# A change to a kernel

A Trainium2 kernel in raw Bass. Each change is traced through the code before it is run; then its result is given, and at the end why.

## The inputs

From the reference program:

~~~python
kernel_name = 'mk_recurrent_d2_jaxref_r8_dbd1b8'
~~~

The reference program's inputs, by name, type and shape:

~~~text
L0_attn_hidden_states: float32 [8, 256, 256]
L0_attn_wq: float32 [256, 256]
L0_attn_bq: float32 [256]
L0_attn_wk: float32 [256, 256]
L0_attn_bk: float32 [256]
L0_attn_wv: float32 [256, 256]
L0_attn_bv: float32 [256]
L0_attn_wo: float32 [256, 256]
L0_attn_bo: float32 [256]
L0_ffn_Wr: float32 [8, 256]
L0_ffn_Wg: float32 [8, 176, 256]
L0_ffn_Wu: float32 [8, 176, 256]
L0_ffn_Wd: float32 [8, 256, 176]
L0_ffn_Wsg: float32 [352, 256]
L0_ffn_Wsu: float32 [352, 256]
L0_ffn_Wsd: float32 [256, 352]
L1_attn_Wq: float32 [2048, 256]
L1_attn_Wk: float32 [2048, 256]
L1_attn_Wv: float32 [2048, 256]
L1_attn_Wg: float32 [2048, 256]
L1_attn_Wo: float32 [256, 2048]
L1_attn_Ws1: float32 [16, 256]
L1_attn_Ws2: float32 [1024, 16]
L1_attn_bs2: float32 [1024]
L1_attn_g_norm_weight: float32 [128]
L1_ffn_rg_w: float32 [16, 256]
L1_ffn_ru_w: float32 [16, 256]
L1_ffn_extra_scale: float32 [16]
L1_ffn_extra_bias: float32 [16]
L1_ffn_Wg: float32 [16, 176, 256]
L1_ffn_Wu: float32 [16, 176, 256]
L1_ffn_Wd: float32 [16, 256, 176]
L1_ffn_Sg: float32 [352, 256]
L1_ffn_Su: float32 [352, 256]
L1_ffn_Sd: float32 [256, 352]
~~~

## The kernel

This version passes the check below. Parts that the changes do not touch are left out, as marked.

~~~python
from contextlib import ExitStack
import numpy as np
import concourse.bass as bass
from concourse import mybir
F32 = mybir.dt.float32
BF16 = mybir.dt.bfloat16
F32R = mybir.dt.float32r
ALU = mybir.AluOpType
ACT = mybir.ActivationFunctionType
AX = mybir.AxisListType
P = 128
BATCH, SEQ, D = 8, 256, 256
TOK = BATCH * SEQ
KC = D // P
TILES = TOK // P
CH = 512
TURNS = TOK // CH
# ... lines 18 to 25 left out
BLK = 3 * P
# ... lines 27 to 31 left out
PROJ = 2 * KC
# ... lines 33 to 35 left out
E1, F1, K1, FS1 = 16, 176, 4, 352
# ... lines 37 to 42 left out
PAIR1 = NH1 // 2
RG = 32
RS = 3 * RG
GUW = 2 * F0
EW = KC * GUW + 2 * D
FS_CHUNKS = -(-FS0 // P)
SW = 2 * KC * FS0 + FS_CHUNKS * D
NB0 = TOK * K0 // P + E0 - 1
NB1 = TOK * K1 // P + E1 - 1
BEHIND = 6
LATE = TILES - BEHIND + 1
# ... lines 54 to 59 stand in the diff
W0F = W0Q + 4 * KC * D
W1O = NH1 * HW
WCOLS = W1O + NH1 * D
W0V = W1O
W0S = W0F
assert W0V + HPQ * CT * D <= WCOLS and W0F + E0 * EW <= (NH1 - 2) * HW and E1 * EW <= WCOLS
# ... lines 66 to 68 left out
    def __init__(self, sem, per, base=0):
        self.sem, self.per, self.base = sem, per, base
    def at(self, turn, n):
        return turn * self.per + (self.base + n)
def build(nc, A, out, phases=3):
    with ExitStack() as ctx:
        def sb(name, shape, dt=F32):
            return ctx.enter_context(nc.sbuf_tensor(name, shape, dt))
# ... lines 77 to 80 left out
        ps = ctx.enter_context(nc.psum_tensor("ps", [P, 8, 512], F32))
        x_res = sb("x_res", [P, TILES, D])
        weights = sb("weights", [P, WCOLS])
        ident = sb("ident", [P, P])
        causal_b, ident_b = sb("causal_b", [P, 2 * P], BF16), sb("ident_b", [P, P], BF16)
        earlier_b, ones_b = sb("earlier_b", [P, P], BF16), sb("ones_b", [P, P], BF16)
        out_bias = sb("out_bias", [P, D])
        block_row, first_row = sb("block_row", [P, NB1]), sb("first_row", [P, E1])
        cols = sb("cols", [P, 16])
        bqs = sb("bqs", [P, KC])
        router0 = sb("router0", [P, KC, E0])
        lower0 = sb("lower0", [P, E0 * E0])
        lower1 = sb("lower1", [P, E1 * E1])
        router1 = sb("router1", [P, KC, 2 * E1])
        expert_rows = sb("expert_rows", [P, 2, E1])
        minus_half = sb("minus_half", [P, 64])
        rope = sb("rope", [P, 3, SEQ])
        keep_a = sb("keep_a", [P, BLK])
        keep_w = sb("keep_w", [P, BLK])
        causal = weights[:, W0S + NH1 * M:W0S + NH1 * M + P]
        s1w = sb("s1w", [P, KC, RS])
# ... lines 102 to 107 stand in the diff
            pass
        work = sb("work", [P, LEFT])
        S_AT = LEFT - KC * TOK
        room = {"attention": S_AT, "blocks": S_AT, "stay": S_AT, "slots": S_AT, "experts": S_AT, "route1": LEFT}
        used = {"attention": 0, "blocks": 0, "stay": 0, "slots": SPLIT1, "experts": 0, "route1": S_AT}
        def carve(loop, *shape, parts=P, dt=F32):
            n = int(np.prod(shape))
            words = n if dt is not BF16 else (n + 1) // 2
            at = used[loop]
            used[loop] += words
            assert used[loop] <= room[loop], (loop, used[loop], room[loop])
            ap = work[0:parts, at:at + words]
            if dt is not F32:
                ap = ap.bitcast(dt)[:, 0:n]
            if len(shape) == 1:
                return ap
            names = "abcd"[:len(shape)]
            return ap.rearrange(f"p ({' '.join(names)}) -> p {' '.join(names)}",
                                **dict(zip(names, shape)))
        G_NORM = cols[:, 8:9]
        BQ, BK, BV, BO = (cols[:, 2 * i:2 * i + 2] for i in range(4))
        x_first, x_loaded, w0_loaded = sem("x_first"), sem("x_loaded"), sem("w0_loaded")
# ... lines 130 to 133 left out
        def part(at, *shape):
            n = int(np.prod(shape))
# ... lines 136 to 141 left out
        class Norm:
# ... lines 143 to 186 left out
            def pe_turn(self, pe, t, kc, banks=None):
                if kc == 0:
                    pe.wait_ge(self.xn_ready.sem, self.xn_ready.at(t, self.T))
                for c in range(self.T):
                    last = pe.transpose((banks or self.banks)[kc][:, c * P:(c + 1) * P], self.xn_of(t, c)[:, kc * P:(kc + 1) * P], ident[:, :])
# ... lines 192 to 195 left out
            def act_copy(self, act, t, kc, banks=None):
                act.wait_ge(self.xn_turned.sem, self.xn_turned.at(t, KC if self.shared and not banks else kc + 1))
                act.copy(self.xT[:, kc, :], (banks or self.banks)[kc]).then_inc(self.xT_ready.sem, 1)
# ... lines 199 to 216 left out
        xb = carve("blocks", RINGX, D)
        yb = carve("blocks", RINGY, D)
# ... lines 219 to 228 left out
        S = work[:, S_AT:LEFT].rearrange("p (c d) -> p c d", c=TILES)
# ... lines 230 to 252 left out
        class Route:
            def __init__(self, name, experts, top, blocks, words, lower, loop, keep, before=None):
                self.E, self.top, self.NB, self.words, self.lower = experts, top, blocks, words, lower
                def signal(what, done):
                    return Count(before.signals[what].sem, 0, done) if before else Count(sem("route_" + what), 0)
                names = "shifted", "exp_done", "mask_ready", "ranked", "rank_read", "slots_ready", "blocks_ready", "scattered"
                self.signals = {n: signal(n, 16 * TILES * K0 if n == "scattered" else 1) for n in names}
                (self.shifted, self.exp_done, self.mask_ready, self.ranked, self.rank_read, self.slots_ready,
                 self.blocks_ready, self.scattered) = self.signals.values()
                self.step_sem, self.steps = (before.step_sem, before.steps) if before else (sem("route_step"), [0])
                E = experts
# ... lines 264 to 266 left out
                self.raised = carve(loop, TILES, E) if top == K1 else None
# ... lines 268 to 279 left out
                self.index = carve(keep, top, TILES, dt=mybir.dt.int32)
                self.expert = carve(keep, blocks, dt=mybir.dt.int32)
# ... lines 282 to 285 left out
            def row(self, ap):
                return ap.unsqueeze(2).broadcast_to([P, TILES, self.E])
# ... lines 288 to 312 left out
            def dve_raise(self, dve, scale_row):
                self.step(dve, dve.tensor_tensor(self.raised, self.probs, scale_row.unsqueeze(1).broadcast_to([P, TILES, self.E]), ALU.mult))
                self.step(dve, dve.tensor_scalar(self.raised, self.raised, 1.0, None, ALU.add))
            def dve_bias(self, dve, bias_row):
                self.step(dve, dve.tensor_tensor(self.probs, self.probs, bias_row.unsqueeze(1).broadcast_to([P, TILES, self.E]), ALU.add))
            def dve_best(self, dve, k):
                v = self.left if k else self.probs
                best = self.coef[:, k, :] if self.raised is None else self.best
                first = first_row[:, E1 - self.E:E1].unsqueeze(1).broadcast_to([P, TILES, self.E])
# ... lines 322 to 346 left out
            def pe_rank(self, pe, bank):
                E = self.E
                pe.wait_ge(self.mask_ready.sem, self.mask_ready.at(0, 1))
                for c in range(TILES):
                    n = TILES - c
                    pe.matmul(ps[:, bank, (c + 1) * E:(TILES + 1) * E].rearrange("p (c e) -> p c e", e=E), ones_b[:, :],
                              self.mask_b[:, c, :].unsqueeze(1).broadcast_to([P, n, E]), start=c == 0, stop=False,
# ... lines 354 to 366 left out
            def dve_starts(self, dve):
# ... lines 368 to 370 left out
                self.step(dve, dve.tensor_tensor(cube, low, self.blocks.unsqueeze(1).broadcast_to([P, E, E]), ALU.mult))
                self.step(dve, dve.tensor_reduce(self.start, cube, AX.X, ALU.add))
                self.step(dve, dve.tensor_tensor(self.end, self.start, self.blocks, ALU.add))
            def dve_ranks(self, dve):
                rank = self.pos[:, 0:TILES, :]
                self.step(dve, dve.scalar_tensor_tensor(rank, self.start.unsqueeze(1).broadcast_to([P, TILES, self.E]), float(P),
# ... lines 377 to 381 left out
            def dve_index(self, dve):
                dve.tensor_copy(self.index, self.at).then_inc(self.slots_ready.sem, 1)
# ... lines 384 to 391 left out
            def dve_owners(self, dve):
# ... lines 393 to 395 left out
                self.step(dve, dve.tensor_tensor(cube, block_row[:, 0:NB].unsqueeze(2).broadcast_to([P, NB, E]),
                                                 self.end.unsqueeze(1).broadcast_to([P, NB, E]), ALU.is_ge))
# ... lines 398 to 400 left out
            def pool_scatter(self, pool, rows, c, k, src, done=None):
                pool.indirect_dma_start(out=rows, out_offset=bass.IndirectOffsetOnAxis(ap=self.index[:, k, c:c + 1], axis=0),
                                        in_=src, in_offset=None).then_inc(done or self.scattered.sem, 16)
            def at_all(self):
                return 16 * TILES * self.top
        route0 = Route("layer0", E0, K0, NB0, EW, lower0, "stay", "stay")
        xg0 = nc.dram_tensor("xg0", (NB0 * P, D), F32, kind="Internal").ap()
        yg0 = nc.dram_tensor("yg0", (NB0 * P, D), F32, kind="Internal").ap()
# ... lines 409 to 411 left out
        ZERO_PARTS = -(-NB0 // ZB) - (-NB1 // ZB)
        heads_by_part = nc.dram_tensor("heads_by_part", (TURNS * KC * HPQ * P, 2 * CH), F32, kind="Internal").ap()
# ... lines 414 to 416 left out
        xb_loaded = [sem(f"xb_loaded{n}") for n in range(RINGX)]
        y_stored = [sem(f"y_stored{n}") for n in range(RINGY)]
# ... lines 419 to 435 left out
        def split_heads(eng, t, n):
            index, ring = t * PROJ + n, n % 2
            eng.wait_ge(full_ready.sem, full_ready.at(t, n + 1))
            if index >= 2:
                eng.wait_ge(halves_written[ring], 16 * 4 * (index // 2))
# ... lines 441 to 609 left out
        def act_heads(act, t, n, bank):
            which, mt = n % 2, n // 2
            index = t * PROJ + n
            act.wait_ge(proj_done.sem, proj_done.at(t, n + 1))
            if index >= 2:
                act.wait_ge(lower_ready.sem, lower_ready.at(0, index - 1))
# ... lines 616 to 674 left out
        def dve_attention0(dve):
# ... lines 676 to 692 left out
            def keep_out(t, bb):
# ... lines 694 to 697 left out
                dve.tensor_tensor(S[:, at:at + ST, :], ps[:, 6 + bb, :].rearrange("p (c d) -> p c d", c=ST),
                                  out_bias[:, :].unsqueeze(1).broadcast_to([P, ST, D]), ALU.add).then_inc(s0_ready.sem, 1)
            def beside(t, s):
# ... lines 701 to 719 left out
                if t < TURNS - 1:
                    if s == 1:
                        if t == 0:
                            dve.wait_ge(x_loaded, 16)
# ... lines 724 to 762 left out
        def pe_blocks0(pe):
# ... lines 764 to 768 left out
            def turn_x(n):
                m = n - NB0 - BEHIND
                if n < NB0:
                    pe.wait_ge(xb_loaded[n % RINGX], 16 * (n // RINGX + 1))
# ... lines 773 to 793 left out
            def gate_up(b):
# ... lines 795 to 797 left out
                for kc in range(KC):
                    last = pe.matmul(ps[:, 2 + b % 2, 0:GUW], xbT[:, b % 2, kc * P:(kc + 1) * P],
                                     experts0[:, bass.ds(offset[b] + kc * GUW, GUW)], start=kc == 0, stop=kc == KC - 1)
                last.then_inc(gu_done, 1)
            def turn_h(n, chunks):
# ... lines 803 to 805 left out
                for f in range(chunks):
                    last = pe.transpose(ps[:, 4 + n % 2, f * P:(f + 1) * P], h_pad[:, n % 2, f * P:(f + 1) * P], ident[:, :])
                last.then_inc(h_turned, 1)
            def down(b):
# ... lines 810 to 813 left out
                pe.matmul(ps[:, 6 + b % 2, 0:D], hbT[:, b % 2, 0:P], experts0[:, bass.ds(offset[b] + at, D)],
                          start=True, stop=False)
                pe.matmul(ps[:, 6 + b % 2, 0:D], hbT[:, b % 2, P:2 * P], experts0[:, bass.ds(offset[b] + (at + D), D)],
# ... lines 817 to 872 left out
        def pe_late(pe, place):
            def turn(m):
# ... lines 875 to 879 left out
                for kc in range(KC):
                    last = pe.transpose(ps[:, 6 + m % 2, kc * P:(kc + 1) * P], xn_late[:, m - LATE, kc * P:(kc + 1) * P], ident[:, :])
# ... lines 882 to 905 left out
        def act_blocks0(act):
            def copy_x(n):
# ... lines 908 to 913 left out
                act.copy(xbT[:, n % 2, part], ps[:, n % 2, part]).then_inc(x_copied, 1)
# ... lines 915 to 920 left out
            def copy_y(b):
                act.wait_ge(y_done, b + 1)
                if b >= RINGY:
                    act.wait_ge(y_stored[b % RINGY], 16 * (b // RINGY))
                act.copy(yb[:, b % RINGY, :], ps[:, 6 + b % 2, 0:D]).then_inc(y_copied, 1)
            def out_tanh(c):
# ... lines 927 to 929 left out
                act.activation(out_thb[:, c % 2, :], zb[:, c % RINGY, :], ACT.Tanh, scale=0.25).then_inc(out_th_ready, 1)
# ... lines 931 to 954 left out
        def act_late(act, m):
# ... lines 956 to 958 left out
            act.copy(xT_late[:, m % 2, :], ps[:, 6 + m % 2, 0:D]).then_inc(x_copied, 1)
        def dve_blocks0(dve):
# ... lines 961 to 982 left out
            def combine(c):
                n = NB0 + c
                z = zb[:, c % RINGY, :]
                dve.wait_ge(y_done, n + 1)
                dve.wait_ge(yk_loaded[c % 2], 32 * (c // 2 + 1))
                if c >= RINGY:
                    dve.wait_ge(x1_ready, c - RINGY + 1)
# ... lines 990 to 994 left out
            def gate_out(c):
                z = zb[:, c % RINGY, :]
                dve.wait_ge(out_th_ready, c + 1)
                dve.scalar_tensor_tensor(z, out_thb[:, c % 2, :], 1.0, z, ALU.add, ALU.mult).then_inc(z_gated, 1)
            def add_out(c):
                xs = x_res[:, c, :]
                dve.wait_ge(z_mixed, c + 1)
                dve.scalar_tensor_tensor(xs, zb[:, c % RINGY, :], 0.25, xs, ALU.mult, ALU.add).then_inc(x1_ready, 1)
# ... lines 1003 to 1063 left out
        def pool_blocks0(pool):
            def mix(c):
                pool.wait_ge(z_gated, c + 1)
                z = zb[:, c % RINGY, :]
# ... lines 1068 to 1073 left out
            def fetch(c):
                if c == 0:
                    pool.wait_ge(x_turned, NB0)
                    for n in range(RINGY):
                        pool.wait_ge(y_stored[n], 16 * len(range(n, NB0, RINGY)))
                if c >= 2:
                    pool.wait_ge(z_ready, c - 1)
                for k in range(K0):
                    pool.indirect_dma_start(out=yk[:, c % 2, k, :], out_offset=None, in_=yg0[:, :],
                                            in_offset=bass.IndirectOffsetOnAxis(ap=route0.index[:, k, c:c + 1], axis=0))\
# ... lines 1084 to 1114 left out
        xs = carve("slots", RINGS, D)
# ... lines 1116 to 1121 left out
        rot_s = carve("slots", 2, 2, SEQ)
        qk = carve("slots", 4, 2, SEQ)
        v1 = carve("slots", 4, ST, DK)
        gate = carve("slots", 4, ST, DK)
        assert used["slots"] <= S_AT - 256
# ... lines 1127 to 1133 stand in the diff
        xs_scattered = [sem(f"xs_scattered{n}") for n in range(RINGS)]
        squares = og
        def after_stack_loaded(n, per):
            return Count(stack_loaded[n], per, 16 * len(range(n, TURNS * STACKS, RINGQ)))
        def after_halves_written(n, per):
            return Count(halves_written[n], per, 16 * 4 * TURNS * PROJ // 2)
        s1_done, s_done, cum_done = count("s1_done", 1), count("s_done", PAIR1), count("cum_done", PAIR1)
        qk_done, vg_done, a_done, ok_done = after_stack_loaded(0, NH1), count("vg_done", NH1), after_stack_loaded(1, NH1), count("ok_done", PAIR1)
        qe_turned, w2_done, o_done = count("qe_turned", PAIR1), after_stack_loaded(2, NH1), after_stack_loaded(3, NH1)
        og_turned, out1_done = after_halves_written(0, PAIR1), after_halves_written(1, PAIR1)
        s1_upper, es_ready = count("s1_upper", 1), count("es_ready", PAIR1)
        raw_ready, gate_tanh = after_stack_loaded(4, NH1), count("gate_tanh", NH1)
        okp_ready, qeT_ready, ssq_ready = count("okp_ready", PAIR1), count("qeT_ready", PAIR1), count("ssq_ready", NH1)
        ogT_ready, s1_kept = count("ogT_ready", PAIR1), count("s1_kept", 1)
        s1_ready, s_clipped, enz_ready = count("s1_ready", 1), count("s_clipped", PAIR1), count("enz_ready", PAIR1)
        aT_ready, w2T_ready, rot_s_ready = count("aT_ready", NH1), count("w2T_ready", NH1), count("rot_s_ready", NH1)
        ok_step, oks_ready, sum_step, rs_ready = count("ok_step", 2 * PAIR1), count("oks_ready", PAIR1), count("sum_step", PAIR1), count("rs_ready", PAIR1)
        gate_ready, og_ready = count("gate_ready", NH1), count("og_ready", PAIR1)
        rot_c_ready, qk_ready, qe_ready = count("rot_c_ready", NH1), count("qk_ready", NH1), count("qe_ready", PAIR1)
        es_lower, x1_upper, x1_lower = count("es_lower", PAIR1), count("x1_upper", 1), count("x1_lower", 1)
        vg_upper, vg_lower_even, vg_lower_odd = count("vg_upper", NH1), count("vg_lower_even", PAIR1), count("vg_lower_odd", PAIR1)
        rms_step, comb_ready = count("rms_step", 2 * PAIR1), count("comb_ready", PAIR1)
        LAST = PAIR1 - 1
# ... lines 1157 to 1160 left out
        SEQ_END = BATCH - 1
# ... lines 1162 to 1169 left out
        def pe_slots(pe, t, part, beside=False):
            xT = norm1.xT
            def slot_rank(turn, bank=0):
                pe.wait_ge(norm1.xT_ready.sem, norm1.xT_ready.at(turn, KC))
                for kc in range(KC):
                    last = pe.matmul(ps[0:RS, bank, 0:SEQ], s1w[:, kc, :], xT[:, kc, :], start=kc == 0, stop=kc == KC - 1)
                last.then_inc(s1_done.sem, 1)
            def slot_scores(pp):
                if pp % PAIR1 == 0:
                    pe.wait_ge(s1_ready.sem, s1_ready.at(t, pp // PAIR1 + 1))
                if pp:
                    pe.wait_ge(enz_ready.sem, enz_ready.at(t, pp))
                heads = s2_split[:, pp % PAIR1 * P:(pp % PAIR1 + 1) * P]
# ... lines 1183 to 1194 left out
            def queries_keys(h):
                if h % NH1 == 0:
                    pe.wait_ge(norm1.xT_ready.sem, norm1.xT_ready.at(t, KC * (h // NH1 + 1)))
                if h % 2 == 0:
                    pe.wait_ge(w1_loaded[h // 2 % PAIR1], 16)
# ... lines 1200 to 1206 left out
            def values_gates(n, c, terms=range(KC * len(TERMS))):
                if 0 in terms:
                    if c == 0:
                        pe.wait_ge(x1_lower.sem, x1_lower.at(t, n // PAIR1 + 1))
# ... lines 1211 to 1249 left out
            def turn_qe(pp):
                pe.wait_ge(qe_ready.sem, qe_ready.at(t, pp + 1))
                for c in range(ST):
                    last = pe.transpose(ps[:, 1, c * P:(c + 1) * P], qe[:, c, :], ident[:, :])
# ... lines 1254 to 1264 left out
            def turn_og(pp):
                pe.wait_ge(og_ready.sem, og_ready.at(t, pp + 1))
                for hh in range(2):
                    for c in range(ST):
                        last = pe.transpose(ps[:, 1, hh * SEQ + c * P:hh * SEQ + (c + 1) * P], og[:, hh, c, :], ident[:, :])
                last.then_inc(og_turned.sem, 1)
            def project(pp):
                if pp == 0:
                    pe.wait_ge(wo1_loaded, 16 * PAIR1)
# ... lines 1274 to 1285 left out
            def pair(pp):
                further, ahead, now, behind = steps(pp, part)
                if pp == LAST and ahead:
                    pe.wait_ge(enz_ready.sem, enz_ready.at(t, PAIR1))
# ... lines 1290 to 1347 left out
            for pp in range(1, PAIR1 + 1):
                pair(pp)
        def act_slots(act, t, part, beside=False):
            def slot_rank(turn, bank=0):
                act.wait_ge(s1_done.sem, s1_done.at(turn, 1))
                for g in range(2):
                    act.copy(s1_split[g * RG:g * RG + R1, :], ps[g * RG:g * RG + R1, bank, 0:SEQ])
                act.copy(s1_split[2 * RG:RS, :], ps[2 * RG:RS, bank, 0:SEQ]).then_inc(s1_upper.sem, 1)
# ... lines 1356 to 1359 left out
            def upper_x(turn):
                act.wait_ge(norm1.xT_ready.sem, norm1.xT_ready.at(turn, KC))
                act.copy(x1_split[:, 0, :, :], norm1.xT).then_inc(x1_upper.sem, 1)
            def upper_vg(n):
                act.wait_ge(w1_loaded[n % PAIR1], 16)
                for hh in range(2):
                    act.copy(w_vg[:, n % 2, 0, :, hh * 2 * DK:(hh + 1) * 2 * DK],
                             w1(2 * n + hh, 2 * KC * DK, 2 * KC * DK).rearrange("p (k w) -> p k w", k=KC))\
                       .then_inc(vg_upper.sem, 1)
            def copy_qk(h):
                act.wait_ge(qk_done.sem, qk_done.at(t, h + 1))
                act.copy(raw[:, h % 2, :, :].rearrange("p a b -> p (a b)"), ps[:, 2, :]).then_inc(raw_ready.sem, 1)
            def gates(n, c):
# ... lines 1373 to 1375 left out
                act.copy(v1[:, a:a + 2, c, :], vg[:, :, 0, :])
# ... lines 1377 to 1397 left out
            for pp in (0,) if part == "first" else range(1, PAIR1 + 1):
# ... lines 1399 to 1429 left out
                if now:
                    act.wait_ge(qe_turned.sem, qe_turned.at(t, pp + 1))
                    act.copy(qeT, ps[:, 1, 0:SEQ]).then_inc(qeT_ready.sem, 1)
# ... lines 1433 to 1444 left out
            act.wait_ge(out1_done.sem, out1_done.at(t, PAIR1))
            act.copy(S[:, bass.ds(t * ST, ST), :], ps[:, 7, :].rearrange("p (c d) -> p c d", c=ST)).then_inc(s1_kept.sem, 1)
        def dve_slots(dve, t, x_next, part, beside=None):
# ... lines 1448 to 1509 left out
            for pp in (0,) if part == "first" else range(1, PAIR1 + 1):
# ... lines 1511 to 1514 left out
                if now:
                    keep(2 * pp, a_done, aT, keep_a, aT_ready)
                    keep(2 * pp + 1, a_done, aT, keep_a, aT_ready)
# ... lines 1518 to 1521 left out
                if now:
# ... lines 1523 to 1531 left out
                    dve.tensor_tensor(oks.rearrange(flat), okz.rearrange(flat),
                                      okmax.rearrange("p c h -> p (c h)").unsqueeze(2).broadcast_to([P, ST * 2, M]), ALU.subtract)\
# ... lines 1534 to 1554 left out
                if now:
                    keep(2 * pp, w2_done, w2T, keep_w, w2T_ready)
                    keep(2 * pp + 1, w2_done, w2T, keep_w, w2T_ready)
# ... lines 1558 to 1573 left out
        def pool_slots(pool, t, part, beside=None):
            def rotate(h):
                pool.wait_ge(raw_ready.sem, raw_ready.at(t, h + 1))
                pool.tensor_tensor(qk[:, h % 4, :, :], raw[:, h % 2, :, :],
                                   rope[:, 0, :].unsqueeze(1).broadcast_to([P, 2, SEQ]), ALU.mult).then_inc(rot_c_ready.sem, 1)
# ... lines 1579 to 1615 left out
            for pp in (0,) if part == "first" else range(1, PAIR1 + 1):
# ... lines 1617 to 1629 left out
                    rotate_end(2 * pp + 2)
                    rotate(2 * pp + 3)
                    rotate_end(2 * pp + 3)
                if further:
                    lower_vg(pp + 2)
                if beside is not None:
# ... lines 1636 to 1652 stand in the diff
        x4_turned, x4_copied = again(x_turned, UNITS + BEHIND), again(x_copied, UNITS + BEHIND)
        gu4_done, th4_ready, half4_step, h4_ready, y4_done, y4_copied = (
            again(n, UNITS) for n in (gu_done, th_ready, half_step, h_ready, y_done, y_copied))
        h4_turned, h4T_copied = again(h_turned, NB0), again(hT_copied, NB0)
        x4_loaded = [again(xb_loaded[n], 16 * len(range(n, NB0, RINGX))) for n in range(RINGX)]
        y4_stored = [again(y_stored[n], 16 * len(range(n, NB0, RINGY))) for n in range(RINGY)]
# ... lines 1659 to 1664 stand in the diff
            def expert_of(b):
                offset[b] = pe.value_load(route1.expert[0:1, b:b + 1], min_val=0, max_val=(E1 - 1) * EW)
            def turn_x(n):
                pe.wait_ge(x4_loaded[n % RINGX].sem, x4_loaded[n % RINGX].at(0, 16 * (n // RINGX + 1)))
                if n >= 2:
# ... lines 1670 to 1675 stand in the diff
                if b >= 2:
                    pe.wait_ge(h4_ready.sem, h4_ready.at(0, b - 1))
                for kc in range(KC):
                    last = pe.matmul(ps[:, 2 + b % 2, 0:GUW], xb4T[:, b % 2, kc * P:(kc + 1) * P],
                                     experts1[:, bass.ds(offset[b] + kc * GUW, GUW)], start=kc == 0, stop=kc == KC - 1)
                last.then_inc(gu4_done.sem, 1)
            def turn_h(n, chunks):
# ... lines 1683 to 1685 left out
                for f in range(chunks):
                    last = pe.transpose(ps[:, 4 + n % 2, f * P:(f + 1) * P], h4[:, n % 2, f * P:(f + 1) * P], ident[:, :])
                last.then_inc(h4_turned.sem, 1)
            def down(b):
                pe.wait_ge(h4T_copied.sem, h4T_copied.at(0, b + 1))
                if b >= 2:
                    pe.wait_ge(y4_copied.sem, y4_copied.at(0, b - 1))
                at = KC * GUW
                pe.matmul(ps[:, 6 + b % 2, 0:D], h4T[:, b % 2, 0:P], experts1[:, bass.ds(offset[b] + at, D)],
                          start=True, stop=False)
                pe.matmul(ps[:, 6 + b % 2, 0:D], h4T[:, b % 2, P:2 * P], experts1[:, bass.ds(offset[b] + (at + D), D)],
                          start=False, stop=True).then_inc(y4_done.sem, 1)
            def shared_gate_up(n):
                bank = 2 + 2 * ((n - NB1) % 2)
                pe.wait_ge(x4_copied.sem, x4_copied.at(0, n + 1))
                pe.wait_ge(h4_ready.sem, h4_ready.at(0, max(n - 1, NB1)))
                if n == NB1 + 1:
                    pe.wait_ge(h4T_copied.sem, h4T_copied.at(0, NB1))
# ... lines 1704 to 1711 left out
            def shared_down(n):
                pe.wait_ge(h4_ready.sem, h4_ready.at(0, n + 1))
                pe.wait_ge(y4_copied.sem, y4_copied.at(0, n - 1))
# ... lines 1715 to 1722 left out
            pe.wait_ge(cum_done.sem, cum_done.at(SEQ_END, PAIR1))
            turn_x(0)
            pe.wait_ge(f1_loaded, 16 * F1_PARTS)
            for b in range(NB1):
                if b + 1 < NB1:
# ... lines 1728 to 1736 left out
            down(NB1 - 2)
            turn_h(NB1 - 1, 2)
            pe.wait_ge(sh1_loaded.sem, sh1_loaded.at(0, 16))
            for c in range(TILES):
                n = NB1 + c
# ... lines 1742 to 1744 left out
                if c == 0:
                    down(NB1 - 1)
                else:
                    shared_down(n - 1)
            shared_down(UNITS1 - 1)
        def act_blocks1(act):
            def copy_x(n):
# ... lines 1752 to 1757 stand in the diff
                act.wait_ge(gu4_done.sem, gu4_done.at(0, n + 1))
                if n >= 2:
                    act.wait_ge(h4_ready.sem, h4_ready.at(0, n - 1))
# ... lines 1761 to 1769 stand in the diff
                    act.wait_ge(z4_gated.sem, z4_gated.at(0, c - 1))
                act.activation(out_th4[:, c % 2, :], z4[:, c % RINGY, :], ACT.Tanh, scale=0.25).then_inc(out_th4_ready.sem, 1)
            copy_x(0)
            for b in range(NB1):
                copy_x(b + 1)
# ... lines 1775 to 1777 left out
            copy_y(NB1 - 2)
            for c in range(TILES):
                n = NB1 + c
# ... lines 1781 to 1783 left out
                if c == 0:
                    copy_y(NB1 - 1)
# ... lines 1786 to 1789 left out
        def dve_blocks1(dve):
# ... lines 1791 to 1800 left out
            def shared_hidden(n):
                bank, th = 2 + 2 * ((n - NB1) % 2), th4[:, n % 2, :]
# ... lines 1803 to 1808 left out
                dve.wait_ge(h4_turned.sem, h4_turned.at(0, b + 1))
                if b >= 2:
                    dve.wait_ge(y4_done.sem, y4_done.at(0, b - 1))
                dve.tensor_copy(h4T[:, b % 2, 0:2 * P], ps[:, 4 + b % 2, 0:2 * P]).then_inc(h4T_copied.sem, 1)
            def combine(c):
# ... lines 1814 to 1820 stand in the diff
                for k in range(1, K1):
                    done, at = (z4_step, c * (K1 - 2) + k) if k < K1 - 1 else (z4_ready, c + 1)
                    dve.scalar_tensor_tensor(z, yk4[:, c % 2, k, :], route1.coef[:, k, c:c + 1], z, ALU.mult, ALU.add)\
                       .then_inc(done.sem, 1)
                    if k < K1 - 1:
                        dve.wait_ge(done.sem, done.at(0, at))
            def gate_out(c):
                z = z4[:, c % RINGY, :]
# ... lines 1829 to 1832 left out
            def add_out(c):
                xs = x_res[:, c, :]
                dve.wait_ge(z4_mixed.sem, z4_mixed.at(0, c + 1))
                dve.scalar_tensor_tensor(xs, z4[:, c % RINGY, :], 0.25, xs, ALU.mult, ALU.add).then_inc(x2_ready.sem, 1)
            slots_over(dve)
            for b in range(NB1):
# ... lines 1839 to 1841 left out
            copy_h(NB1 - 1)
            for c in range(TILES):
                shared_hidden(NB1 + c)
                if c >= 2:
                    gate_out(c - 2)
                if c >= 1:
                    combine(c - 1)
                if c >= 2:
                    add_out(c - 2)
            combine(TILES - 1)
# ... lines 1852 to 1874 stand in the diff
                     (out_bias[:, :], "bo"), (block_row[:, :], "block_row"), (first_row[:, :], "first_row")]
        NCONST = 16 * (len(const_loads) + len(row_loads))
        w1_loaded = [sem(f"w1_loaded{n}") for n in range(PAIR1)]
        wo1_loaded = sem("wo1_loaded")
        f1_loaded = sem("f1_loaded")
        stored = sem("stored")
        @block.sync
        def _(sp):
            def load_pair(pp):
                at = w1_head(2 * pp + 1)
                sp.dma_start(weights[:, at:at + 2 * HW], A["w1"][:, at:at + 2 * HW]).then_inc(w1_loaded[pp], 16)
            x_tiles = A["x"].rearrange("b (c p) d -> p (b c) d", p=P)
            sp.dma_start(x_res[:, 0:CT, :], x_tiles[:, 0:CT, :]).then_inc(x_first, 16)
            for dst, name in first_loads:
                sp.dma_start(dst[tuple(slice(None) for _ in dst.shape)], A[name]).then_inc(first_loaded, 16)
            for dst, name in const_loads:
                sp.dma_start(dst[tuple(slice(None) for _ in dst.shape)], A[name]).then_inc(consts_loaded, 16)
            for dst, name in row_loads:
                sp.dma_start(dst, A[name].partition_broadcast(P)).then_inc(consts_loaded, 16)
            sp.dma_start(x_res[:, CT:TILES, :], x_tiles[:, CT:TILES, :]).then_inc(x_loaded, 16)
# ... lines 1895 to 1913 left out
            zeros_to = [(rows, b0, min(b0 + ZB, blocks)) for rows, blocks in ((xg0, NB0), (xg1, NB1)) for b0 in range(0, blocks, ZB)]
# ... lines 1915 to 1920 left out
            def load_expert(e):
# ... lines 1922 to 1925 left out
                sp.dma_start(weights[:, at:at + EW], A["f0"][:, e * EW:(e + 1) * EW]).then_inc(f0_loaded, 16)
# ... lines 1927 to 1933 left out
            for n in range(RINGQ, TURNS * STACKS):
# ... lines 1935 to 1942 left out
                if 0 <= n - RINGQ - 2 < ZERO_PARTS:
                    zero_rows(n - RINGQ - 2)
                if t == 2 and i < E0:
                    load_expert(i)
                if t == 2 and i == E0:
# ... lines 1948 to 1953 stand in the diff
                sp.dma_start(xb[:, b % RINGX, :], xg0[b * P:(b + 1) * P, :]).then_inc(xb_loaded[b % RINGX], 16)
            def store_block(b):
                sp.wait_ge(y_copied, b + 1)
                sp.dma_start(yg0[b * P:(b + 1) * P, :], yb[:, b % RINGY, :]).then_inc(y_stored[b % RINGY], 16)
            sp.wait_ge(prob_turned.sem, prob_turned.at(TURNS - 1, HEADS2))
            sp.wait_ge(route0.scattered.sem, route0.scattered.at(0, route0.at_all()))
            for b in range(RINGX):
                load_block(b)
            for b in range(NB0):
                if b + RINGX < NB0:
                    load_block(b + RINGX)
                if b >= 2:
                    store_block(b - 2)
                if 2 <= b < 2 + PAIR1:
                    a = 2 * (b - 2) * D
                    sp.dma_start(weights[:, W1O + a:W1O + a + 2 * D], A["wo1"][:, a:a + 2 * D]).then_inc(wo1_loaded, 16)
            store_block(NB0 - 2)
            store_block(NB0 - 1)
            for pp in range(1, PAIR1):
# ... lines 1973 to 1975 left out
            for t in range(BATCH):
# ... lines 1977 to 1979 left out
                for c in range(ST * t, ST * t + ST):
                    if c >= RINGS:
                        sp.wait_ge(xs_scattered[c % RINGS], 16 * K1 * (c // RINGS))
                    sp.dma_start(xs[:, c % RINGS, :], xn1[c * P:(c + 1) * P, :]).then_inc(xs_loaded[c % RINGS], 16)
            for pp in range(PAIR1):
                a, b = w1_head(2 * pp + 1), w1_head(2 * pp + 1) + 2 * HW
                sp.wait_ge(vg_done.sem, vg_done.at(SEQ_END, 2 * pp + 2))
                sp.dma_start(weights[:, a:b], A["f1"][:, a:b]).then_inc(f1_loaded, 16)
            for pp in range(F1_PARTS - PAIR1):
                a, b = W1O + 2 * pp * D, min(W1O + 2 * (pp + 1) * D, E1 * EW)
                sp.wait_ge(out1_done.sem, out1_done.at(SEQ_END, pp + 1))
                sp.dma_start(weights[:, a:b], A["f1"][:, a:b]).then_inc(f1_loaded, 16)
            def load_block(n):
                if n >= RINGX:
# ... lines 1994 to 2002 stand in the diff
                sp.wait_ge(xs_scattered[n], 16 * K1 * TILES // RINGS)
            for n in range(RINGX):
                load_block(n)
            slots_over(sp)
            sp.dma_start(shared1, A["sh1"]).then_inc(sh1_loaded.sem, 16)
# ... lines 2008 to 2017 stand in the diff
                    load_block(NB1 + c + RINGX)
                if c % 2:
                    sp.wait_ge(x2_ready.sem, x2_ready.at(0, c + 1))
                    sp.dma_start(x_out[:, c - 1:c + 1, :], x_res[:, c - 1:c + 1, :]).then_inc(stored, 16)
            sp.wait_ge(stored, 16 * TILES // 2)
        @block.gpsimd
        def _(pool):
# ... lines 2025 to 2049 left out
            pool.wait_ge(prob_turned.sem, prob_turned.at(TURNS - 1, HEADS2))
            pool.memset(h_pad, 0.0).then_inc(h_cleared, 1)
            pool_blocks0(pool)
            pool_slots(pool, 0, "first")
            for t in range(BATCH):
                def beside(pp):
# ... lines 2056 to 2064 stand in the diff
                        route1.pool_scatter(pool, xg1[:, :], c, k, xs[:, c % RINGS, :], xs_scattered[c % RINGS])
                pool_slots(pool, t, "last" if t == SEQ_END else "middle", beside)
            pool.wait_ge(vg_done.sem, vg_done.at(SEQ_END, NH1))
            pool.memset(h4, 0.0).then_inc(h4_cleared.sem, 1)
            pool_blocks1(pool)
        @block.vector
        def _(dve):
            dve.wait_ge(x_first, 16)
# ... lines 2073 to 2076 left out
            dve.tensor_copy(ident_b[:, :], ident[:, :]).then_inc(bias_done, 1)
            dve.tensor_copy(bias_wide, BV.unsqueeze(2).broadcast_to([P, KC, P])).then_inc(bias_ready0, 1)
# ... lines 2079 to 2082 left out
            dve.tensor_copy(causal_b[:, :].rearrange("p (a n) -> p a n", a=2), causal[:, :].unsqueeze(1).broadcast_to([P, 2, P])).then_inc(bias_done, 1)
            dve.tensor_tensor(earlier_b[:, :], keep_w[:, 0:P], ident[:, :], ALU.subtract).then_inc(bias_done, 1)
# ... lines 2085 to 2143 left out
            with dve.Fori(2, SEQ_END) as t:
                dve_slots(dve, t, lambda c, n: x_res[:, bass.ds((t + 1) * ST + c, n), :], "middle")
# ... lines 2146 to 2148 left out
        def _(act):
            act.wait_ge(x_first, 16)
            act.dma_start(weights[:, W0Q:W0F], A["w0"]).then_inc(w0_loaded, 16)
# ... lines 2152 to 2160 left out
            act.copy(tri_r[:, :], keep_w[:, 0:P])
            act.copy(s2_split[:, :], weights[0:RS, W0S:W0S + NH1 * M]).then_inc(s2_upper, 1)
# ... lines 2163 to 2172 left out
        def _(pe):
            pe.wait_ge(first_loaded, 16 * len(first_loads))
            norm0.pe_all(pe, 0)
            pe.wait_ge(w0_loaded, 16)
# ... lines 2177 to 2186 left out
def _constants():
    p = np.arange(P)
    tri_jt = (p[:, None] <= p[None, :]).astype(np.float32)
    one = np.ones((P, P), np.float32)
    bias = np.where(p[None, :] > p[:, None], np.float32(NEG), np.float32(0)).astype(np.float32)
    keep = np.concatenate([tri_jt, one, tri_jt], 1)
    inv_freq = 1.0 / np.float32(10000.0) ** (np.arange(0, DK, 2, dtype=np.float32) / np.float32(DK))
    ang = (np.arange(SEQ, dtype=np.float32)[:, None] * inv_freq[None, :].astype(np.float32)).astype(np.float32)
    cos, sin = np.cos(ang).T.astype(np.float32), np.sin(ang).T.astype(np.float32)
    def lower(e):
        n = np.arange(e)
# ... lines 2198 to 2203 stand in the diff
        "keep_a": keep * np.float32(SCALE1), "keep_w": keep,
    }
def _chunks(w_t):
    return w_t.reshape(KC, P, -1).transpose(1, 0, 2)
def _down(wd, chunks):
    f = wd.shape[-1]
    rows = np.concatenate([np.swapaxes(wd, -1, -2), np.zeros((*wd.shape[:-2], chunks * P - f, D), wd.dtype)], -2)
    return np.moveaxis(rows.reshape(*wd.shape[:-2], chunks, P, D), -2, -3).reshape(*wd.shape[:-2], P, chunks * D)
def _experts(wg, wu, wd):
    gu = np.concatenate([wg, wu], 1)
    e, n, _ = gu.shape
    gu = gu.reshape(e, n, KC, P).transpose(0, 3, 2, 1).reshape(e, P, KC * n)
    return np.concatenate([gu, _down(wd, 2)], 2).transpose(1, 0, 2).reshape(P, -1)
def _shared(sg, su, sd):
    gu = np.stack([sg, su], 0).reshape(2, -1, KC, P).transpose(3, 2, 0, 1).reshape(P, -1)
    return np.concatenate([gu, _down(sd, -(-sd.shape[1] // P))], 1)
def layout(i):
    c = _constants()
    heads_in = np.arange(D).reshape(KC, 4, HPQ, HD0).transpose(0, 2, 1, 3).reshape(-1)
    order = {"bq": heads_in, "bk": heads_in, "bv": slice(None), "bo": slice(None)}
    col = [i["L0_attn_" + n][order[n]].reshape(KC, P).T for n in ("bq", "bk", "bv", "bo")]
    c["cols"] = np.concatenate([*col, i["L1_attn_g_norm_weight"].reshape(DK, 1), np.zeros((P, 7), np.float32)], 1)
    c["x"] = i["L0_attn_hidden_states"]
    rows = {"wq": heads_in, "wk": heads_in, "wv": slice(None), "wo": slice(None)}
    c["w0"] = np.stack([_chunks(i["L0_attn_" + n][rows[n]].T) for n in ("wq", "wk", "wv", "wo")], 1).reshape(P, -1)
# ... lines 2229 to 2231 left out
    c["block_row"] = np.arange(NB1, dtype=np.float32)
    c["first_row"] = np.arange(E1, 0, -1).astype(np.float32)
# ... lines 2234 to 2236 left out
    c["router1"] = _chunks(np.concatenate([i["L1_ffn_rg_w"], i["L1_ffn_ru_w"]], 0).T)
    pad = np.zeros((RG - R1, D), np.float32)
    c["s1w"] = _chunks(np.concatenate([i["L1_attn_Ws1"], pad] * 3, 0).T)
    pad = np.zeros((RG - R1 - 1, NH1 * M), np.float32)
    c["s2w"] = np.concatenate([i["L1_attn_Ws2"].T, i["L1_attn_bs2"][None, :], pad] * 3, 0)
    c["extra_scale"], c["extra_bias"] = i["L1_ffn_extra_scale"], i["L1_ffn_extra_bias"]
    wq, wk, wv, wg = (i["L1_attn_" + n].T.reshape(KC, P, NH1, DK).transpose(2, 1, 0, 3) for n in ("Wq", "Wk", "Wv", "Wg"))
    vg = np.concatenate([wv, wg], 3)
    def halves(w):
        w = w.reshape(PAIR1, 2, P, KC, 2, HALF).transpose(0, 2, 4, 3, 1, 5)
        return w.reshape(PAIR1, P, 2 * KC * DK)
    units = np.stack([halves(wq), halves(wk)], 1).reshape(NH1, P, 2 * KC * DK)
    heads = np.concatenate([units, vg.reshape(NH1, P, -1)], 2)
    c["w1"] = heads[::-1].transpose(1, 0, 2).reshape(P, -1)
    c["wo1"] = i["L1_attn_Wo"].T.reshape(NH1, DK, D).transpose(1, 0, 2).reshape(P, -1)
    return {k: np.ascontiguousarray(v) for k, v in c.items()}
def kernel(**inputs):
    import concourse.bacc as bacc
    from concourse.bass_utils import run_bass_kernel_spmd
    arrays = layout({k: np.asarray(v) for k, v in inputs.items()})
    nc = bacc.Bacc("TRN2", target_bir_lowering=False, num_devices=1)
    A = {k: nc.dram_tensor("in_" + k, v.shape, mybir.dt.from_np(v.dtype), kind="ExternalInput").ap()
         for k, v in arrays.items()}
    out = nc.dram_tensor("out_x", (BATCH, SEQ, D), F32, kind="ExternalOutput").ap()
    build(nc, A, out)
    r = run_bass_kernel_spmd(nc, [{"in_" + k: v for k, v in arrays.items()}], core_ids=[0])
    return r.results[0]["out_x"]
~~~

## The check

Each version is built for the chip and then run in the instruction-level simulator with its race detector on. The run must end, and the outputs must be finite and agree with the reference within bounds. A version can fail by a data race, a semaphore race, a deadlock, NaN or inf, wrong values, a read of memory that it has not written, or a refusal by the build. The simulator fills memory that was never written with NaN and refuses most reads of bytes that still belong to an earlier tile.

## Change 1, to the kernel above

~~~diff
--- before.py
+++ after.py
@@ -54,6 +54,7 @@
 assert F0 == F1 and FS0 == FS1
 RINGX, RINGY, RINGS = 4, 3, 4
 RINGT = 4
+RINGY1 = 12 * RINGY
 HCOLS = FS_CHUNKS * P
 W0SH = 0
 W0Q = W0SH + SW
@@ -102,6 +103,7 @@
         tri_r, ones_r = sb("tri_r", [P, P], F32R), sb("ones_r", [P, P], F32R)
         s1_split, s2_split = sb("s1_split", [RS, SEQ], F32R), sb("s2_split", [RS, NH1 * M], F32R)
         g_half = sb("g_half", [P, 1])
+        token_row = sb("token_row", [P, TILES * K1])
         LEFT = (nc.sbuf_bytes_remaining // 4) - 8
         SPLIT1 = 2 * KC * SEQ + 2 * 2 * KC * 4 * DK + 2 * SEQ
         with nc.sbuf_tensor("split", [P, SPLIT1], F32R) as split:
@@ -1127,7 +1129,8 @@
         used["keep1"], room["keep1"] = S_AT - 256, S_AT
         route1 = Route("layer1", E1, K1, NB1, EW, lower1, "route1", "keep1", route0)
         xg1 = nc.dram_tensor("xg1", (NB1 * P, D), F32, kind="Internal").ap()
-        yg1 = nc.dram_tensor("yg1", (NB1 * P, D), F32, kind="Internal").ap()
+        ids1 = nc.dram_tensor("ids1", (NB1 * P, 1), F32, kind="Internal").ap()
+        yk1 = nc.dram_tensor("yk1", (K1 * TOK + NB1 * P, D), F32, kind="Internal").ap()
         xn1 = nc.dram_tensor("xn1", (TOK, D), F32, kind="Internal").ap()
         xn1_stored = sem("xn1_stored")
         xs_loaded = [sem(f"xs_loaded{n}") for n in range(RINGS)]
@@ -1636,17 +1639,21 @@
                     beside(pp)
         x4 = carve("experts", RINGX, D)
         xb4T = carve("experts", 2, D)
-        y4 = carve("experts", RINGY, D)
         h4 = carve("experts", 2, 2 * P)
         h4T = carve("experts", 2, HCOLS)
         th4 = carve("experts", 2, HCOLS)
         out_th4 = carve("experts", 2, D)
         yk4 = carve("experts", 2, K1, D)
         z4 = carve("experts", RINGY, D)
+        y4 = carve("experts", RINGY1, D)
         assert used["experts"] <= S_AT - 256 - SW
         shared1 = work[:, S_AT - 256 - SW:S_AT - 256]
         experts1 = weights[:, 0:E1 * EW]
         UNITS1 = NB1 + TILES
+        ids_rows = carve("experts", P, parts=NB1)
+        ids_f, ids_i = carve("experts", NB1), carve("experts", NB1, dt=mybir.dt.int32)
+        IDS_AT = 22
+        IDS_EARLY = 2 * (BATCH - 2) * PAIR1 - TILES * K1
         F1_PARTS = PAIR1 + (E1 * EW - W1O + 2 * D - 1) // (2 * D)
         def again(sem, done):
             return Count(sem, 0, done)
@@ -1659,6 +1666,9 @@
         yk4_loaded = [again(yk_loaded[n], 16 * K0 * TILES // 2) for n in range(2)]
         z4_ready, out_th4_ready, z4_gated, z4_mixed, x2_ready = (
             again(n, TILES) for n in (z_ready, out_th_ready, z_gated, z_mixed, x1_ready))
+        ids_cleared, ids_loaded, ids_copied = again(x_first, 16), again(x_loaded, 16), again(w0_loaded, 16)
+        ids_ready = again(w0_loaded, 17)
+        y4_spread = [again(xs_scattered[n], 16 * K1 * TILES // RINGS) for n in range(RINGY)]
         h4_cleared, z4_step, sh1_loaded = again(h_cleared, 1), again(z_step, 0), again(f0_loaded, 16 * (E0 + 1))
         def pe_blocks1(pe):
             offset = {}
@@ -1670,6 +1680,9 @@
                     pe.wait_ge(x4_copied.sem, x4_copied.at(0, n - 1))
                 for kc in range(KC):
                     last = pe.transpose(ps[:, n % 2, kc * P:(kc + 1) * P], x4[:, n % RINGX, kc * P:(kc + 1) * P], ident[:, :])
+                if n == IDS_AT + RINGX:
+                    pe.wait_ge(ids_loaded.sem, ids_loaded.at(0, 16))
+                    last = pe.transpose(ps[:, n % 2, D:D + NB1], ids_rows, ident[0:NB1, 0:NB1])
                 last.then_inc(x4_turned.sem, 1)
             def gate_up(b):
                 pe.wait_ge(x4_copied.sem, x4_copied.at(0, b + 1))
@@ -1752,6 +1765,8 @@
                 act.wait_ge(x4_turned.sem, x4_turned.at(0, n + 1))
                 if n >= 2:
                     act.wait_ge(gu4_done.sem, gu4_done.at(0, n - 1))
+                if n == IDS_AT + RINGX:
+                    act.copy(ids_f, ps[:, n % 2, D:D + NB1]).then_inc(ids_copied.sem, 1)
                 act.copy(xb4T[:, n % 2, :], ps[:, n % 2, 0:D]).then_inc(x4_copied.sem, 1)
             def tanh(n, width):
                 bank = 2 + n % 2 if n < NB1 else 2 + 2 * ((n - NB1) % 2)
@@ -1761,9 +1776,9 @@
                 act.activation(th4[:, n % 2, 0:width], ps[:, bank, 0:width], ACT.Tanh, scale=0.5).then_inc(th4_ready.sem, 1)
             def copy_y(b):
                 act.wait_ge(y4_done.sem, y4_done.at(0, b + 1))
-                if b >= RINGY:
-                    act.wait_ge(y4_stored[b % RINGY].sem, y4_stored[b % RINGY].at(0, 16 * (b // RINGY)))
-                act.copy(y4[:, b % RINGY, :], ps[:, 6 + b % 2, 0:D]).then_inc(y4_copied.sem, 1)
+                if b >= RINGY1:
+                    act.wait_ge(y4_spread[b % RINGY].sem, y4_spread[b % RINGY].at(0, 16 * ((b - RINGY1) // RINGY + 1)))
+                act.copy(y4[:, b % RINGY1, :], ps[:, 6 + b % 2, 0:D]).then_inc(y4_copied.sem, 1)
             def out_tanh(c):
                 act.wait_ge(z4_ready.sem, z4_ready.at(0, c + 1))
                 if c >= 2:
@@ -1814,7 +1829,7 @@
                 n = NB1 + c
                 z = z4[:, c % RINGY, :]
                 dve.wait_ge(y4_done.sem, y4_done.at(0, n + 1))
-                dve.wait_ge(yk4_loaded[c % 2].sem, yk4_loaded[c % 2].at(0, 16 * K1 * (c // 2 + 1)))
+                dve.wait_ge(yk4_loaded[c % 2].sem, yk4_loaded[c % 2].at(0, 16 * (c // 2 + 1)))
                 dve.scalar_tensor_tensor(z, yk4[:, c % 2, 0, :], route1.coef[:, 0, c:c + 1], ps[:, 6 + n % 2, 0:D],
                                          ALU.mult, ALU.add).then_inc(y4_copied.sem, 1)
                 dve.wait_ge(y4_copied.sem, y4_copied.at(0, n + 1))
@@ -1852,23 +1867,36 @@
             for c in (TILES - 2, TILES - 1):
                 gate_out(c)
                 add_out(c)
+        def give_id(pool, n):
+            c, k = n // K1, n % K1
+            pool.indirect_dma_start(out=ids1[:, :], out_offset=bass.IndirectOffsetOnAxis(ap=route1.index[:, k, c:c + 1], axis=0),
+                                    in_=token_row[:, n:n + 1], in_offset=None).then_inc(route1.scattered.sem, 16)
         def pool_blocks1(pool):
             def fetch(c):
                 if c >= 2:
                     pool.wait_ge(z4_ready.sem, z4_ready.at(0, c - 1))
-                for k in range(K1):
-                    pool.indirect_dma_start(out=yk4[:, c % 2, k, :], out_offset=None, in_=yg1[:, :],
-                                            in_offset=bass.IndirectOffsetOnAxis(ap=route1.index[:, k, c:c + 1], axis=0))\
-                        .then_inc(yk4_loaded[c % 2].sem, 16)
+                pool.dma_start(yk4[:, c % 2, :, :], yk1[0:K1 * TOK, :].rearrange("(k c p) d -> c p k d", k=K1, p=P)[c])\
+                    .then_inc(yk4_loaded[c % 2].sem, 16)
+            for n in range(IDS_EARLY, TILES * K1):
+                give_id(pool, n)
+            pool.wait_ge(ids_copied.sem, ids_copied.at(0, 1))
+            pool.tensor_copy(ids_i, ids_f).then_inc(ids_ready.sem, 1)
+            pool.wait_ge(ids_ready.sem, ids_ready.at(0, 1))
+            for b in range(NB1):
+                pool.wait_ge(y4_copied.sem, y4_copied.at(0, b + 1))
+                if b >= RINGY:
+                    pool.wait_ge(y4_spread[b % RINGY].sem, y4_spread[b % RINGY].at(0, 16 * (b // RINGY)))
+                pool.indirect_dma_start(out=yk1[:, :], out_offset=bass.IndirectOffsetOnAxis(ap=ids_i[:, b:b + 1], axis=0),
+                                        in_=y4[:, b % RINGY1, :], in_offset=None).then_inc(y4_spread[b % RINGY].sem, 16)
             for n in range(RINGY):
-                pool.wait_ge(y4_stored[n].sem, y4_stored[n].at(0, 16 * len(range(n, NB1, RINGY))))
+                pool.wait_ge(y4_spread[n].sem, y4_spread[n].at(0, 16 * len(range(n, NB1, RINGY))))
             for c in range(TILES):
                 fetch(c)
         block = ctx.enter_context(nc.Block())
         first_loads = [(ident, "ident"), (cols, "cols")]
         const_loads = [(causal, "causal"), (router0, "router0"),
                        (lower0, "lower0"), (lower1, "lower1"), (router1, "router1"), (rope, "rope"),
-                       (keep_a, "keep_a"), (keep_w, "keep_w"), (s1w, "s1w"),
+                       (token_row, "token_row"), (keep_a, "keep_a"), (keep_w, "keep_w"), (s1w, "s1w"),
                        (weights[0:RS, W0S:W0S + NH1 * M], "s2w")]
         row_loads = [(expert_rows[:, 0, :], "extra_scale"),
                      (expert_rows[:, 1, :], "extra_bias"),
@@ -1948,6 +1976,7 @@
                     sp.dma_start(shared0, A["sh0"]).then_inc(f0_loaded, 16)
                 if t == 2 and i == E0 + 2:
                     load_pair(0)
+                    sp.dma_start(ids1.rearrange("(b p) o -> b (p o)", p=P), A["no_row"]).then_inc(ids_cleared.sem, 16)
             def load_block(b):
                 if b >= RINGX:
                     sp.wait_ge(x_turned, b - RINGX + 1)
@@ -1994,9 +2023,6 @@
                     sp.wait_ge(x4_turned.sem, x4_turned.at(0, n - RINGX + 1))
                 src = xg1[n * P:(n + 1) * P, :] if n < NB1 else xn1[(n - NB1) * P:(n - NB1 + 1) * P, :]
                 sp.dma_start(x4[:, n % RINGX, :], src).then_inc(x4_loaded[n % RINGX].sem, 16)
-            def store_block(b):
-                sp.wait_ge(y4_copied.sem, y4_copied.at(0, b + 1))
-                sp.dma_start(yg1[b * P:(b + 1) * P, :], y4[:, b % RINGY, :]).then_inc(y4_stored[b % RINGY].sem, 16)
             sp.wait_ge(vg_done.sem, vg_done.at(SEQ_END, NH1))
             sp.wait_ge(xn1_stored, 16 * BATCH)
             for n in range(RINGS):
@@ -2008,10 +2034,9 @@
             for b in range(NB1):
                 if b + RINGX < UNITS1:
                     load_block(b + RINGX)
-                if b >= 2:
-                    store_block(b - 2)
-            store_block(NB1 - 2)
-            store_block(NB1 - 1)
+                if b == IDS_AT:
+                    sp.wait_ge(route1.scattered.sem, route1.scattered.at(0, route1.at_all()))
+                    sp.dma_start(ids_rows, ids1.rearrange("(b p) o -> b (p o)", p=P)).then_inc(ids_loaded.sem, 16)
             x_out = out.rearrange("b (c p) d -> p (b c) d", p=P)
             for c in range(TILES):
                 if NB1 + c + RINGX < UNITS1:
@@ -2056,9 +2081,13 @@
                     if t < SCATTER_FROM:
                         return
                     if t == SCATTER_FROM and pp == 1:
+                        pool.wait_ge(ids_cleared.sem, ids_cleared.at(0, 16))
                         pool.wait_ge(route1.slots_ready.sem, route1.slots_ready.at(0, 1))
                     at, pairs = (t - SCATTER_FROM) * PAIR1 + pp - 1, (BATCH - SCATTER_FROM) * PAIR1
-                    for n in range(at * TILES * K1 // pairs, (at + 1) * TILES * K1 // pairs):
+                    here = range(at * TILES * K1 // pairs, (at + 1) * TILES * K1 // pairs)
+                    if len(here) == 1:
+                        give_id(pool, 2 * at - here[0])
+                    for n in here:
                         c, k = n // K1, n % K1
                         if k == 0:
                             pool.wait_ge(xs_loaded[c % RINGS], 16 * (c // RINGS + 1))
@@ -2198,6 +2227,9 @@
         return np.ascontiguousarray(np.broadcast_to((n[None, :] < n[:, None]).astype(np.float32).reshape(1, e * e), (P, e * e)))
     return {
         "ident": np.eye(P, dtype=np.float32),
+        "token_row": (np.arange(K1)[None, None, :] * TOK + np.arange(TILES)[None, :, None] * P + p[:, None, None])
+        .reshape(P, TILES * K1).astype(np.float32),
+        "no_row": (K1 * TOK + np.arange(NB1 * P)).astype(np.float32).reshape(NB1, P),
         "causal": bias,
         "lower0": lower(E0), "lower1": lower(E1),
         "rope": np.stack([np.concatenate([a, a], 0) for a in (cos, sin, -sin)], 1),
~~~

### Trace

1. Hunks in order.
- `RINGY1 = 12 * RINGY` = 36, and a new SBUF tensor `token_row` [128, 64].
- DRAM: `yg1` goes; `ids1` (NB1*128, 1) and `yk1` (4*2048 + NB1*128, 256) come.
- Carve "experts": `y4` moves last with 36 slots; `ids_rows`, `ids_f`, `ids_i`, `IDS_AT = 22` and `IDS_EARLY` follow.
- Semaphores reused: `ids_cleared` on `x_first`, `ids_loaded` on `x_loaded`, `ids_copied` and `ids_ready` on `w0_loaded`, `y4_spread` on `xs_scattered`.
- PE adds a transpose at block 26; ACT adds a copy into `ids_f` and a new ring wait; DVE takes a new `yk4_loaded` count.
- Pool adds `give_id`, a cast, 79 scatters and one plain DMA per fetch.
- SP loads `token_row`, `no_row` and `ids_rows`, and loses `store_block`.
- Scatter schedule and host constants change.

2. Constants. NB1 = 2048*4/128 + 15 = 79. DK = 128 and HW = 1024. NH1 = 16 fits `E1 * EW` = 16*1216 = 19456 <= WCOLS = 16384 + 4096, so PAIR1 = 8. IDS_EARLY = 2*6*8 - 64 = 32. `SCATTER_FROM` is defined in an unseen line; the formula presumes 2.

3. Are all 64 ids given once? With 48 pairs, `here` runs from floor(4at/3). At 0 it is [0], giving id 0; at 1, [1], id 1; at 2 it has two members and gives none; at 3, [4], id 6-4 = 2; at 4, [5], id 3; at 6, [8], id 4; at 46, [61], id 31. That is 32 ids, 0 to 31, and `range(IDS_EARLY, TILES * K1)` gives 32 to 63. The total is 64*16 = 1024 = `at_all()`, above the base 16*TILES*K0. The block scatters themselves go to `xs_scattered`, so nothing else printed adds to this semaphore for route1.

4. Id contents. `token_row[p, c*4+k]` = k*2048 + c*128 + p, unique below 8192. `no_row` runs 8192..18303, and `yk1` has 8192 + 10112 = 18304 rows. Empty slots thus scatter to private rows, and no index repeats within a DMA. All rows 0..8191 are written because each pair owns one slot. The fetch view `(k c p) d -> c p k d`, indexed by c, is [128, 4, 256], equal to `yk4[:, c % 2]`.

5. Is `ids1` initialised before the scatters? SP writes all 79x128 words, adding 16 to `x_first` (32). Pool waits `ids_cleared.at(0, 16)` = 32 before `slots_ready`, hence before the first `give_id`. The later read waits for all 1024 increments, which matters since the Trainium skill says only the full completion count orders DMAs.

6. Space, as y4 grew by 33*256 words. Words: x4 1024, xb4T 512, h4 512, h4T 768, th4 768, out_th4 512, yk4 2048, z4 768, y4 9216; sum 16128. The ids add 128 + 79 + 79 = 286, giving 16414.
Named tensors in bytes: x_res 16384, weights 81920, identities and masks 1792, out_bias 1024, small rows 452, routers and triangles about 1600 with E0 = 8, expert_rows and minus_half 384, rope 3072, keeps 3072, s1w 768, tri/ones 1024, splits 5120, g_half and token_row 260; about 116,900. From about 212,800 that leaves about 95,900 bytes, so LEFT is near 23,970, S_AT near 19,870, and the limit S_AT - 256 - 2176 near 17,440. The assert holds with about 1,310 words over, and the ids, carved after it, stay about 1,030 words below `shared1`. Padding per tensor takes only part of that; an unknown allocator reserve is the residual doubt.

7. Aliasing with slots. h4 moves from 2304 to 1536. The split area is 5632 words; x1_split and w_vg appear to occupy 0..5120, though `part` calls are unseen. Pool's memset waits `vg_done.at(SEQ_END, NH1)`, the last reader of w_vg. y4 (6912..16128) overlays other slot buffers: its first write follows `y4_done`, which follows `h4T_copied` from DVE after `slots_over(dve)`, and PE's and ACT's own slot programs. `ids_rows` is loaded by SP after `slots_over(sp)`. The body of `slots_over` is left out.

8. The added transpose. At n = 26, bank 0, input [79, 128], identity [79, 79], output [128, 79] at columns 256..334, fp32 throughout. PE waits `x_loaded` 32. `last` moves to it, and matmuls complete in order, so `x4_turned` covers all three. Does its flag hurt the x data? Clearing written bits does not clear data and nothing accumulates. ACT reads both after `x4_turned` 27. PE next writes bank 0 at n = 28 after `x4_copied` 27, incremented by the later ACT copy on a strict FIFO.

9. Cast. ACT raises `w0_loaded` from 16 to 17; pool waits 17, copies fp32 to int32 in SBUF, raises it to 18 and waits 18 (`again(w0_loaded, 17).at(0, 1)`). Ids are below 2^24. The only other printed wait, PE's `w0_loaded` 16, lies far earlier.

10. Ring. Base of `y4_spread[n]` is 16*4*16/4 = 256, exactly what c % 4 = n produced, and SP waited on that before loading x4. Pool b = 0,1,2 issue freely; b = 3 waits spread[0] 16; b = 78 waits spread[0] 16*26. So one DMA per semaphore is in flight and an intermediate value is unambiguous. ACT b = 36 reuses slot 0 and waits 16*1, b = 39 reuses slot 3 (spread[0], second) and waits 32, b = 78 reuses slot 42 % 36 = 6: block 42 is the 15th of class 0, and (78-36)//3+1 = 15. Each matches. Final waits are 27, 26, 26 scatters.

11. Deadlock? SP at b = 22 issues `load_block(26)`, needing 23 turns, then waits for scatters that pool issues without waiting on blocks. PE stops at turn 26 until ids arrive; no copy_y beyond 25 is needed, under 36. Pool then drains. After 36, ACT waits for scatters that pool can issue since blocks 0.. are copied. No cycle.

12. Removed waits. `store_block` waited on `y4_copied`; pool now does, at b+1 up to 79. The `y4_stored` waits are replaced in both places. Fetch c >= 2 keeps `z4_ready` c-1; DVE waits 16*(c//2+1), one DMA per tile. c = 0 and 2 share a semaphore, but fetch 2 follows z4_ready 1, which follows the wait for fetch 0.

13. `token_row` is in `const_loads`, so NCONST counts it. Pool's wait on constants is unseen, but DVE's routing precedes `slots_ready` and uses constants from the same counter.

14. Weighing: counts, indices and ring arithmetic close. The riskiest access is ACT's overwrite of a y4 slot while pool's scatter reads it, closed by `y4_spread[...].at(0, 16 * ((b - RINGY1) // RINGY + 1))`. Space and the hidden `slots_over` are the residual risks. The forecast is a pass.

Verdict before the run: it passes the check (chance of passing: 82 in 100).

### Result

The version passed the check. It also gave the right result on a Trainium2 chip.

## Why change 1 passed

A near version failed with a data race:

~~~text
RaceCondition: Single-core race (core 0)
WRITE(yk1) without proper synchronization with prior op WRITE(yk1) that updates xs_scattered1 to 512, but this WRITE only waited on xs_scattered1 >= 496. Both are SDMA packets (numbered per (queue, engine) ring, over the whole run, in the order their producers registered them): prior is packet #238 on SWDGE queue 0 (qPoolDynamic) engine 9; current is packet #239 on SWDGE queue 0 (qPoolDynamic) engine 9: same ring (engine 9), but no packet from #238 up to (not including) #239 carries DMB or WB, and a bit on the later packet itself orders nothing before it. Remedy: DMB or WB on the earlier packe [cut]
[cut]
~~~

From that version to this one:

~~~diff
--- before.py
+++ after.py
@@ -1131,5 +1131,5 @@
         xg1 = nc.dram_tensor("xg1", (NB1 * P, D), F32, kind="Internal").ap()
         ids1 = nc.dram_tensor("ids1", (NB1 * P, 1), F32, kind="Internal").ap()
-        yk1 = nc.dram_tensor("yk1", (K1 * TOK + P, D), F32, kind="Internal").ap()
+        yk1 = nc.dram_tensor("yk1", (K1 * TOK + NB1 * P, D), F32, kind="Internal").ap()
         xn1 = nc.dram_tensor("xn1", (TOK, D), F32, kind="Internal").ap()
         xn1_stored = sem("xn1_stored")
@@ -2230,5 +2230,5 @@
         "token_row": (np.arange(K1)[None, None, :] * TOK + np.arange(TILES)[None, :, None] * P + p[:, None, None])
         .reshape(P, TILES * K1).astype(np.float32),
-        "no_row": np.broadcast_to(np.float32(K1 * TOK) + p.astype(np.float32), (NB1, P)).copy(),
+        "no_row": (K1 * TOK + np.arange(NB1 * P)).astype(np.float32).reshape(NB1, P),
         "causal": bias,
         "lower0": lower(E0), "lower1": lower(E1),
~~~

The easiest thing to break was the set of output rows that the 79 scatters into `yk1` write. Pool orders scatter b only behind scatter b-3, by `y4_spread[b % RINGY].at(0, 16 * (b // RINGY))`, so up to three are in flight. The Trainium skill says a DMA's landing is ordered only by waiting for its full completion count; sharing a ring is not enough. In-flight scatters must therefore touch different rows.

Rows 0..8191 each belong to one token and one k. Empty slots keep their `no_row` id, `K1 * TOK + np.arange(NB1 * P)`, which is 8192..18303 and unique across all blocks. `yk1` has 8192 + 10112 = 18304 rows to hold them.

The near version used 8192 + p in every block, so two blocks with the same slot p empty wrote one row. Its message has a write that takes `xs_scattered1` to 512 = 256 + 16*16, which is block 46, against one ordered only to 496, the wait made for block 46. The later write is likely block 47; the message does not name it. Only the two lines on ids and size differ.

`fetch` reads `yk1[0:K1 * TOK, :]`, so the shared rows were never read. By the code the overlap could not change the output; the near version on a chip is not run.

The trace in hindsight. The forecast was right. Step 4 decided it: "Empty slots thus scatter to private rows", 8192..18303. It drew the conclusion "no index repeats within a DMA", while the case needs no repeat across the three scatters in flight. Step 10 counted one DMA per semaphore but did not join the two facts, and step 14 named the ACT reuse of `y4` as the riskiest access. Steps 2 (`SCATTER_FROM`), 6 (E0 = 8), 7 (`part`, `slots_over`) and 13 rested on left-out lines or a guess. The pass settles the space and, for the simulator, the order behind `slots_over`. The chip run shows a right result.

To carry over. When several indirect scatters into one DRAM tensor may be in flight together, check that their row indices are disjoint across those DMAs, dump rows for padding included, or that each waits for the previous one's full count.
